# Attention phase: the final scaling of each head's output moves from the Vector engine to GpSimd, with the output stores and the Vector loop rearranged to suit

A Trainium2 kernel in raw Bass, reviewed for correctness before it was run.

## The reference

~~~python
import numpy as np
import jax
import jax.numpy as jnp
def _softmax(x, axis=-1):
    return jax.nn.softmax(x, axis=axis)
def _gelu(x):
    return jax.nn.gelu(x, approximate=True)
def _silu(x):
    return jax.nn.silu(x)
def _sigmoid(x):
    return jax.nn.sigmoid(x)
def _layernorm(x, axis=-1, eps=1e-05):
    m = jnp.mean(x, axis=axis, keepdims=True)
    v = jnp.var(x, axis=axis, keepdims=True)
    return (x - m) / jnp.sqrt(v + eps)
def _scatter_add(tgt, idx, src, axis=0):
    return tgt.at[idx].add(src)
def _segment_sum(src, seg, n):
    return jax.ops.segment_sum(src, seg, n)
kernel_name = 'mk_seq_preln_d2_jaxref_r8_b7c2e4'
def setup_inputs(seed: int=0):
    np.random.seed(seed)
    _w = jnp.asarray
    def _L0_attn_setup():
        import jax, jax.numpy as jnp
        import numpy as np
        B, T = (4, 256)
        D_MODEL = 128
        N_HEADS = 8
        HEAD_DIM = 32
        KV_LRANK = 64
        def _orthogonalize_per_head(w):
            chunks = w.reshape(N_HEADS, HEAD_DIM, D_MODEL)
            def ns(m):
                A = m @ m.T
                Bm = 1.5 * jnp.eye(HEAD_DIM, dtype=m.dtype) - 0.5 * A
                return Bm @ m
            return jax.vmap(ns)(chunks).reshape(w.shape)
        key = jax.random.key(seed)
        ks = jax.random.split(key, 6)
        def lin(k, out_dim, in_dim):
            bound = 1.0 / np.sqrt(in_dim)
            return jax.random.uniform(k, (out_dim, in_dim), jnp.float32, -bound, bound)
        Wq = _orthogonalize_per_head(lin(ks[0], N_HEADS * HEAD_DIM, D_MODEL))
        return {'x': jax.random.normal(ks[1], (B, T, D_MODEL), jnp.float32), 'Wq': Wq, 'Wkv_down': lin(ks[2], KV_LRANK, D_MODEL), 'Wk_up': lin(ks[3], N_HEADS * HEAD_DIM, KV_LRANK), 'Wv_up': lin(ks[4], N_HEADS * HEAD_DIM, KV_LRANK), 'Wo': lin(ks[5], D_MODEL, N_HEADS * HEAD_DIM)}
    _L0_attn_in = _L0_attn_setup()
    def _L0_ffn_setup():
        import jax, jax.numpy as jnp
        import numpy as np
        B, S, D, E, F = (2, 128, 128, 14, 256)
        key = jax.random.key(seed)
        k0, k1, k2, k3 = jax.random.split(key, 4)
        h = jax.random.normal(k0, (B, S, D), jnp.float32)
        gate_w = jax.random.normal(k1, (E, D), jnp.float32) * 0.02
        w1 = jax.random.normal(k2, (E, D, F), jnp.float32) * (1.0 / np.sqrt(D).astype(np.float32))
        b1 = jnp.zeros((E, F), jnp.float32)
        w2 = jax.random.normal(k3, (E, F, D), jnp.float32) * (1.0 / np.sqrt(F).astype(np.float32))
        b2 = jnp.zeros((E, D), jnp.float32)
        return {'h': h, 'gate_w': gate_w, 'w1': w1, 'b1': b1, 'w2': w2, 'b2': b2}
    _L0_ffn_in = _L0_ffn_setup()
    def _L1_attn_setup():
        import jax, jax.numpy as jnp
        import numpy as np
        D_MODEL = 128
        N_HEADS = 16
        HEAD_DIM = D_MODEL // N_HEADS
        EPS = 1e-06
        def _feature_map(t):
            return jax.nn.relu(t) + EPS
        key = jax.random.key(seed)
        ks = jax.random.split(key, 5)
        b, s = (2, 256)
        x = jax.random.normal(ks[0], (b, s, D_MODEL), dtype=jnp.float32)
        scale = 1.0 / np.sqrt(D_MODEL)
        Wq = jax.random.normal(ks[1], (D_MODEL, D_MODEL), dtype=jnp.float32) * scale
        Wk = jax.random.normal(ks[2], (D_MODEL, D_MODEL), dtype=jnp.float32) * scale
        Wv = jax.random.normal(ks[3], (D_MODEL, D_MODEL), dtype=jnp.float32) * scale
        Wo = jax.random.normal(ks[4], (D_MODEL, D_MODEL), dtype=jnp.float32) * scale
        return {'x': x, 'Wq': Wq, 'Wk': Wk, 'Wv': Wv, 'Wo': Wo}
    _L1_attn_in = _L1_attn_setup()
    def _L1_ffn_setup():
        import math
        import jax, jax.numpy as jnp
        import numpy as np
        D_MODEL = 128
        D_FF = 512
        N_EXPERTS = 8
        CAPACITY_FACTOR = 1.25
        L, B = (64, 8)
        def _route(tokens, router_w):
            T = tokens.shape[0]
            E = router_w.shape[0]
            capacity = int(math.ceil(T / E * CAPACITY_FACTOR))
            logits = tokens @ router_w.T
            probs = jax.nn.softmax(logits, axis=-1)
            top1_idx = jnp.argmax(probs, axis=-1)
            top1_prob = jnp.max(probs, axis=-1)
            order = jnp.lexsort((-top1_prob, top1_idx))
            sorted_e = top1_idx[order]
            counts = jnp.bincount(top1_idx, length=E)
            start = jnp.cumsum(counts) - counts
            pos_in_group = jnp.arange(T) - start[sorted_e]
            keep_sorted = pos_in_group < capacity
            keep = jnp.zeros((T,), bool).at[order].set(keep_sorted)
            return jnp.where(keep, top1_idx, 0).astype(jnp.int32)
        key = jax.random.key(seed)
        ks = jax.random.split(key, 6)
        s_in = 1.0 / math.sqrt(D_MODEL)
        s_ff = 1.0 / math.sqrt(D_FF)
        return {'x': jax.random.normal(ks[0], (L, B, D_MODEL), dtype=jnp.float32), 'router_w': jax.random.uniform(ks[1], (N_EXPERTS, D_MODEL), minval=-s_in, maxval=s_in), 'W1': jax.random.uniform(ks[2], (N_EXPERTS, D_MODEL, D_FF), minval=-s_in, maxval=s_in), 'b1': jax.random.uniform(ks[3], (N_EXPERTS, D_FF), minval=-s_in, maxval=s_in), 'W2': jax.random.uniform(ks[4], (N_EXPERTS, D_FF, D_MODEL), minval=-s_ff, maxval=s_ff), 'b2': jax.random.uniform(ks[5], (N_EXPERTS, D_MODEL), minval=-s_ff, maxval=s_ff)}
    _L1_ffn_in = _L1_ffn_setup()
    _d = {'L0_attn_x': _L0_attn_in['x'], 'L0_attn_Wq': _L0_attn_in['Wq'], 'L0_attn_Wkv_down': _L0_attn_in['Wkv_down'], 'L0_attn_Wk_up': _L0_attn_in['Wk_up'], 'L0_attn_Wv_up': _L0_attn_in['Wv_up'], 'L0_attn_Wo': _L0_attn_in['Wo'], 'L0_ffn_gate_w': _L0_ffn_in['gate_w'], 'L0_ffn_w1': _L0_ffn_in['w1'], 'L0_ffn_b1': _L0_ffn_in['b1'], 'L0_ffn_w2': _L0_ffn_in['w2'], 'L0_ffn_b2': _L0_ffn_in['b2'], 'L1_attn_Wq': _L1_attn_in['Wq'], 'L1_attn_Wk': _L1_attn_in['Wk'], 'L1_attn_Wv': _L1_attn_in['Wv'], 'L1_attn_Wo': _L1_attn_in['Wo'], 'L1_ffn_router_w': _L1_ffn_in['router_w'], 'L1_ffn_W1': _L1_ffn_in['W1'], 'L1_ffn_b1': _L1_ffn_in['b1'], 'L1_ffn_W2': _L1_ffn_in['W2'], 'L1_ffn_b2': _L1_ffn_in['b2']}
    _x0 = _d['L0_attn_x']
    _d['L0_attn_x'] = jax.random.normal(jax.random.fold_in(jax.random.key(seed), 1), (8, 1024, 128), dtype=_x0.dtype)
    del _x0
    return _d
def reference(L0_attn_x, L0_attn_Wq, L0_attn_Wkv_down, L0_attn_Wk_up, L0_attn_Wv_up, L0_attn_Wo, L0_ffn_gate_w, L0_ffn_w1, L0_ffn_b1, L0_ffn_w2, L0_ffn_b2, L1_attn_Wq, L1_attn_Wk, L1_attn_Wv, L1_attn_Wo, L1_ffn_router_w, L1_ffn_W1, L1_ffn_b1, L1_ffn_W2, L1_ffn_b2):
    def _L0_attn_ref(x, Wq, Wkv_down, Wk_up, Wv_up, Wo):
        import jax, jax.numpy as jnp
        import numpy as np
        B, T = (4, 256)
        D_MODEL = 128
        N_HEADS = 8
        HEAD_DIM = 32
        KV_LRANK = 64
        def _orthogonalize_per_head(w):
            chunks = w.reshape(N_HEADS, HEAD_DIM, D_MODEL)
            def ns(m):
                A = m @ m.T
                Bm = 1.5 * jnp.eye(HEAD_DIM, dtype=m.dtype) - 0.5 * A
                return Bm @ m
            return jax.vmap(ns)(chunks).reshape(w.shape)
        b, t, _ = x.shape
        q = (x @ Wq.T).reshape(b, t, N_HEADS, HEAD_DIM)
        kv_latent = x @ Wkv_down.T
        k = (kv_latent @ Wk_up.T).reshape(b, t, N_HEADS, HEAD_DIM)
        v = (kv_latent @ Wv_up.T).reshape(b, t, N_HEADS, HEAD_DIM)
        scale = HEAD_DIM ** (-0.5)
        scores = jnp.einsum('bqhd,bkhd->bhqk', q, k) * scale
        attn = jax.nn.softmax(scores, axis=-1)
        out = jnp.einsum('bhqk,bkhd->bqhd', attn, v)
        out = out.reshape(b, t, N_HEADS * HEAD_DIM)
        return out @ Wo.T
    def _L0_ffn_ref(h, gate_w, w1, b1, w2, b2):
        import jax, jax.numpy as jnp
        import numpy as np
        B, S, D, E, F = (2, 128, 128, 14, 256)
        Bb, Ss, Dd = h.shape
        x = h.reshape(Bb * Ss, Dd)
        logits = x @ gate_w.T
        probs = jax.nn.softmax(logits, axis=-1)
        top2_p, top2_i = jax.lax.top_k(probs, 2)
        w = top2_p / jnp.maximum(top2_p.sum(-1, keepdims=True), 1e-10)
        hh = jnp.einsum('nd,edf->nef', x, w1) + b1
        hh = jax.nn.gelu(hh, approximate=False)
        all_out = jnp.einsum('nef,efd->ned', hh, w2) + b2
        n = jnp.arange(x.shape[0])
        out0 = all_out[n, top2_i[:, 0]]
        out1 = all_out[n, top2_i[:, 1]]
        moe_out = w[:, 0:1] * out0 + w[:, 1:2] * out1
        result = jnp.clip(x + moe_out, -100.0, 100.0).reshape(Bb, Ss, Dd)
        return result
    def _L1_attn_ref(x, Wq, Wk, Wv, Wo):
        import jax, jax.numpy as jnp
        import numpy as np
        D_MODEL = 128
        N_HEADS = 16
        HEAD_DIM = D_MODEL // N_HEADS
        EPS = 1e-06
        def _feature_map(t):
            return jax.nn.relu(t) + EPS
        b, s, _ = x.shape
        q = (x @ Wq.T).reshape(b, s, N_HEADS, HEAD_DIM)
        k = (x @ Wk.T).reshape(b, s, N_HEADS, HEAD_DIM)
        v = (x @ Wv.T).reshape(b, s, N_HEADS, HEAD_DIM)
        q = _feature_map(q).transpose(0, 2, 1, 3)
        k = _feature_map(k).transpose(0, 2, 1, 3)
        v = v.transpose(0, 2, 1, 3)
        kv = jnp.einsum('bhsd,bhsm->bhsdm', k, v)
        kv_cum = jnp.cumsum(kv, axis=2)
        out = jnp.einsum('bhsd,bhsdm->bhsm', q, kv_cum)
        k_cum = jnp.cumsum(k, axis=2)
        z = 1.0 / (jnp.einsum('bhsd,bhsd->bhs', q, k_cum) + EPS)
        out = out * z[..., None]
        out = out.transpose(0, 2, 1, 3).reshape(b, s, D_MODEL)
        return out @ Wo.T
    def _L1_ffn_ref(x, router_w, W1, b1, W2, b2):
        import math
        import jax, jax.numpy as jnp
        import numpy as np
        D_MODEL = 128
        D_FF = 512
        N_EXPERTS = 8
        CAPACITY_FACTOR = 1.25
        L, B = (64, 8)
        def _route(tokens, router_w):
            T = tokens.shape[0]
            E = router_w.shape[0]
            capacity = int(math.ceil(T / E * CAPACITY_FACTOR))
            logits = tokens @ router_w.T
            probs = jax.nn.softmax(logits, axis=-1)
            top1_idx = jnp.argmax(probs, axis=-1)
            top1_prob = jnp.max(probs, axis=-1)
            order = jnp.lexsort((-top1_prob, top1_idx))
            sorted_e = top1_idx[order]
            counts = jnp.bincount(top1_idx, length=E)
            start = jnp.cumsum(counts) - counts
            pos_in_group = jnp.arange(T) - start[sorted_e]
            keep_sorted = pos_in_group < capacity
            keep = jnp.zeros((T,), bool).at[order].set(keep_sorted)
            return jnp.where(keep, top1_idx, 0).astype(jnp.int32)
        Lx, Bx, D = x.shape
        T = Lx * Bx
        E = router_w.shape[0]
        tokens = x.reshape(T, D)
        final_e = _route(tokens, router_w)
        out = jnp.zeros_like(tokens)
        for e in range(E):
            h = jax.nn.relu(tokens @ W1[e] + b1[e])
            y = h @ W2[e] + b2[e]
            out = out + jnp.where((final_e == e)[:, None], y, 0.0)
        return out.reshape(Lx, Bx, D)
    x = L0_attn_x
    x = x + _L0_attn_ref(_layernorm(x, axis=-1), L0_attn_Wq, L0_attn_Wkv_down, L0_attn_Wk_up, L0_attn_Wv_up, L0_attn_Wo)
    x = x + _L0_ffn_ref(_layernorm(x, axis=-1), L0_ffn_gate_w, L0_ffn_w1, L0_ffn_b1, L0_ffn_w2, L0_ffn_b2)
    x = x + _L1_attn_ref(_layernorm(x, axis=-1), L1_attn_Wq, L1_attn_Wk, L1_attn_Wv, L1_attn_Wo)
    x = x + _L1_ffn_ref(_layernorm(x, axis=-1), L1_ffn_router_w, L1_ffn_W1, L1_ffn_b1, L1_ffn_W2, L1_ffn_b2)
    return x
_drawn_inputs = setup_inputs
def setup_inputs(seed=0):
    import zlib
    import numpy as np
    out = dict(_drawn_inputs(seed))
    spreads = {'L0_ffn_b1': (0.0, 0.1), 'L0_ffn_b2': (0.0, 0.1)}
    factors = {'L1_ffn_b1': 5.535, 'L1_ffn_b2': 4.466}
    for name, (base, spread) in spreads.items():
        noise = np.random.default_rng([zlib.crc32(name.encode()), seed]).standard_normal(out[name].shape)
        drawn = base * np.exp(spread * noise) if base else spread * noise
        out[name] = jnp.asarray(drawn.astype(out[name].dtype))
    for name, factor in factors.items():
        out[name] = (out[name] * factor).astype(out[name].dtype)
    return out
~~~

## The kernel before

This version passed the check below.

Parts that the change does not touch are left out, as marked.

~~~python
from contextlib import ExitStack
import concourse.bass as bass
from concourse import mybir
F32 = mybir.dt.float32
BF16 = mybir.dt.bfloat16
F16 = mybir.dt.float16
I32 = mybir.dt.int32
U32 = mybir.dt.uint32
ALU = mybir.AluOpType
ACT = mybir.ActivationFunctionType
AX = mybir.AxisListType
P = 128
B, T, D = 8, 1024, 128
NTOK = B * T
TILES = NTOK // P
G = 4
GT = G * P
GROUPS = TILES // G
H0, DH0, LR = 8, 32, 64
HW0 = H0 * DH0
UNITS = B * H0
KT = T // P
HALF = 512
SCALE = float(DH0) ** -0.5
F16_BOUND = 2.0 ** 12
MAX_UNIT = 2.0 ** 14
# ... lines 27 to 30 left out
BT = 256
REGION = NTOK + BT
LN_EPS = 1e-5
FEAT_EPS = 1e-6
# ... lines 35 to 43 left out
def apart(eng, sem, value, passed):
    eng.wait_ge(sem, value)
    eng.sem_inc(passed, 1)
def semaphores(ctx, nc, prefix, odd):
    free = sorted(nc.free_semaphores)
    ids = iter(free[len(free) // 2:] if odd else free[:len(free) // 2])
    held = []
    def sem(name):
        held.append(nc.alloc_semaphore(f"{prefix}_{name}", num=next(ids)))
# ... lines 53 to 55 left out
def constants(nc, c):
    with ExitStack() as ctx:
        sem = semaphores(ctx, nc, "c", True)
        fill, done = sem("fill"), sem("done")
        block = ctx.enter_context(nc.Block())
        @block.gpsimd
        def _(pool):
# ... lines 63 to 67 left out
            nc.gpsimd.affine_select(out=c["ident"][:, :], in_=c["ident"][:, :], compare_op=ALU.not_equal,
                                    fill=1.0, base=0, pattern=[[-1, P]], channel_multiplier=1).then_inc(done, 1)
            nc.gpsimd.affine_select(out=c["tri"][:, :], in_=c["tri"][:, :], compare_op=ALU.is_ge,
                                    fill=0.0, base=0, pattern=[[1, P]], channel_multiplier=-1).then_inc(done, 1)
            nc.gpsimd.affine_select(out=c["stri"][:, :], in_=c["stri"][:, :], compare_op=ALU.is_gt,
                                    fill=0.0, base=0, pattern=[[1, P]], channel_multiplier=-1).then_inc(done, 1)
            nc.gpsimd.iota(c["iota"][:, :], pattern=[[1, 128]], base=0, channel_multiplier=0,
                           allow_small_or_imprecise_dtypes=True).then_inc(done, 1)
            pool.wait_ge(done, 4)
def project(nc, c, X, x_in, w, q2, k2, v0, ESCALE):
    with ExitStack() as ctx:
        def sb(name, shape, dt=F32):
            return ctx.enter_context(nc.sbuf_tensor(name, shape, dt))
# ... lines 81 to 92 left out
        p_xT = ctx.enter_context(nc.psum_tensor("pj_pxT", [P, GT], F32))
        p_lat = ctx.enter_context(nc.psum_tensor("pj_plat", [P, GT], F32))
        p_qk = ctx.enter_context(nc.psum_tensor("pj_pqk", [P, 4, GT], F32))
        p_v = ctx.enter_context(nc.psum_tensor("pj_pv", [P, G, HW0], F32))
# ... lines 97 to 109 left out
        def exists(g):
            return not isinstance(number(g), int) or 0 <= number(g) < GROUPS
        def from_first(eng, sem, value):
            if not (isinstance(value, int) and value <= 0):
                eng.wait_ge(sem, value)
        def groups(eng, iteration, first=-2):
            for g in range(first, 2):
                iteration((g // 2, g % 2))
            with eng.Fori(0, B - 3) as r:
                for i in range(2):
                    iteration((r + 1, i))
# ... lines 121 to 125 left out
        def _(sp):
            def load(g):
                sp.dma_start(x_of(g), x_v[:, bass.ds(number(g), 1)].rearrange("p o t d -> p (o t) d")).then_inc(x_arrived[g[1]], 16)
            def store(g, part, plane, ready, sent, s, dram):
                b, i = g
                apart(sp, ready, 2 * number(g) + s + 1, passed)
# ... lines 132 to 134 left out
            def iteration(g):
# ... lines 136 to 138 left out
                if exists(g):
                    for s, dram in ((0, q2), (1, k2)):
                        store(g, 0, hi, hi_d, hi_out, s, dram)
                        store(g, 1, lo, lo_d, lo_out, s, dram)
                    if g[1] == 1:
                        apart(sp, v_d, number(g) + 1, passed)
# ... lines 145 to 196 left out
        def _(act):
            def high(g, s):
# ... lines 199 to 201 left out
                nc.scalar.copy(hi[:, 2 * s:2 * s + 2, :], p_qk[:, 2 * s:2 * s + 2, :]).then_inc(hi_d, 1)
            def normalise(g):
                n = number(g)
                apart(act, rstd_d, 2 * n + 2, passed)
# ... lines 206 to 210 left out
            def iteration(g):
# ... lines 212 to 225 left out
                if exists(after(g, 2)):
                    normalise(after(g, 2))
            act.wait_ge(bounds_d, 4)
            nc.scalar.activation(bound[:, 0:2], bound[:, 0:2], ACT.Sqrt).then_inc(bound_root, 1)
# ... lines 230 to 311 left out
SLOTS = 4
TURN = 5
SCORES = 2 * KT
RING = SCORES + 1
SCORE_BANKS = tuple(i % 3 for i in range(SLOTS * SCORES - 4)) + (0, 1, 0, 2)
MAX_BANKS = tuple(i % 3 for i in range(SLOTS * RING))
def last_use(banks, i):
    return next(d for d in range(1, len(banks)) if banks[i - d] == banks[i])
POOL_SUMS = (1, 2, 3, 4, 5)
def attend(nc, c, q2, k2, v0, o0, inv0, W0, w, ESCALE):
    with ExitStack() as ctx:
        def sb(name, shape, dt=F32):
            return ctx.enter_context(nc.sbuf_tensor(name, shape, dt))
        sem = semaphores(ctx, nc, "at", True)
        KA, KB = 3 * DH0, 3 * DH0 + 2
        Q = T // 4
        qa = [sb(f"qa{s}", [KB, T], F16) for s in range(SLOTS)]
        ka = [sb(f"ka{s}", [KB, T], F16) for s in range(SLOTS)]
        v = [sb(f"vh{s}", [P, KT, DH0]) for s in range(SLOTS)]
        probs = [sb(f"probs{k}", [P, T]) for k in range(KT)]
        sum_p = [sb(f"sum_p{i}", [P, T]) for i in range(2)]
        halfmax, rowmax = [sb(f"halfmax{i}", [P, KT, 2]) for i in range(2)], sb("rowmax", [P, KT])
        max_hi, max_lo = (sb(n, [KT, P], F16) for n in ("max_hi", "max_lo"))
        od = [sb(f"od{s}", [P, 2, Q]) for s in range(SLOTS)]
        few = [sb(f"few{i}", [P, KT]) for i in range(2)]
        inv = [sb(f"inverse{i}", [P, Q]) for i in range(2)]
        ot = [sb(f"ot{i}", [P, Q]) for i in range(2)]
        p_s = [ctx.enter_context(nc.psum_tensor(f"p_s{i}", [P, HALF], F32)) for i in range(3)]
        p_m = [ctx.enter_context(nc.psum_tensor(f"p_m{i}", [P, HALF], F32)) for i in range(3)]
        p_o = [ctx.enter_context(nc.psum_tensor(f"p_o{i}", [P, 2, Q], F32)) for i in range(2)]
        operands_in = [sem(f"operands_in{s}") for s in range(SLOTS)]
        o_out = [sem(f"o_out{i}") for i in range(2)]
        weights_in = sem("weights_in")
        few_in, inv_stored, inv_in = (sem(n) for n in ("few_in", "inv_stored", "inv_in"))
        (ones_d, max_scores, max_read, max_row, max_T, max_parts, max_hi_d, max_in, scores,
         probs_d, pv_d, sum_p_d, den_d, od_d, inv_d, o_d, passed) = (
            sem(f"{n}") for n in ("ones", "max_scores", "max_read", "max_row", "max_T",
                                     "max_parts", "max_hi_d", "max_in", "scores", "probs", "pv",
                                     "sum_p", "den", "od", "inv", "o", "passed"))
        PV0, O0, OD0, INV0, DEN0, SP0, ONE = SLOTS * KT, SLOTS, 2, 2, 3, len(POOL_SUMS) + 1, 1
        LOADS, LAST = 5, UNITS // SLOTS - 1
        block = ctx.enter_context(nc.Block())
        def after(r, s, n=1):
            return (r, s + n) if s + n < SLOTS else (r + 1, s + n - SLOTS)
        def before(r, s):
            return (r, s - 1) if s else (r - 1, SLOTS - 1)
        def exists(r, s, n=0):
            r, s = after(r, s, n)
            return not isinstance(r, int) or r <= LAST
        def load(sp, r, s):
            u = r * SLOTS + s
            if not (isinstance(r, int) and r == 0):
                apart(sp, pv_d, PV0 + (u - SLOTS + 1) * KT, passed)
            def parts(dram, which):
                return dram[which, bass.ds(u, 1)].rearrange("a o d t -> (o d) a t")
            sp.dma_start(qa[s][0:2 * DH0, :], parts(q2, slice(0, 1)).broadcast_to([DH0, 2, T])).then_inc(operands_in[s], 16)
            sp.dma_start(ka[s][0:2 * DH0, :], parts(k2, slice(0, 2))).then_inc(operands_in[s], 16)
            sp.dma_start(qa[s][2 * DH0:KA, :], q2[1, bass.ds(u, 1)].rearrange("o d t -> (o d) t")).then_inc(operands_in[s], 16)
            sp.dma_start(ka[s][2 * DH0:KA, :], k2[0, bass.ds(u, 1)].rearrange("o d t -> (o d) t")).then_inc(operands_in[s], 16)
            sp.dma_start(v[s][:, :, :].rearrange("p k d -> p (k d)"),
                         v0[bass.ds(u, 1)].rearrange("o p x -> (o p) x")).then_inc(operands_in[s], 16)
        def rows_of_maxima(sp, r, s):
            apart(sp, max_parts, ONE + r * SLOTS + s + 1, passed)
            sp.dma_start(qa[s][KA:KA + 1, :], max_hi[:, :]).then_inc(max_in, 16)
            sp.dma_start(qa[s][KA + 1:KB, :], max_lo[:, :]).then_inc(max_in, 16)
        def store(sp, r, s):
            u = r * SLOTS + s
            apart(sp, o_d, O0 + u + 1, passed)
            sp.dma_start(o0[bass.ds(u, 1)].rearrange("o d (j q) -> (o j) d q", j=4), ot[s % 2][:, :]).then_inc(o_out[s % 2], 16)
        def gather_sums(sp, r, s):
            u = r * SLOTS + s
            apart(sp, od_d, OD0 + u + 1, passed)
            apart(sp, inv_d, INV0 + u - 1, passed)
            sp.dma_start(few[s % 2][:, :], od[s][0:P:DH0, 1, :]).then_inc(few_in, 16)
        def spread_inverses(sp, r, s):
            u = r * SLOTS + s
            apart(sp, inv_d, INV0 + u + 1, passed)
            sp.dma_start(inv0[bass.ds(u, 1)].rearrange("o (p e) -> (o p) e", p=P), few[s % 2][:, :]).then_inc(inv_stored, 16)
            apart(sp, inv_stored, ONE + (u + 1) * 16, passed)
            apart(sp, o_d, O0 + u - 1, passed)
            sp.dma_start(inv[s % 2][:, :], inv0[bass.ds(u, 1)].rearrange("o (j q) -> (o j) q", j=4).unsqueeze(1)
                         .broadcast_to([4, DH0, Q])).then_inc(inv_in, 16)
        @block.sync
        def _(sp):
            for sm in (max_parts, max_in, few_in, inv_stored, inv_in, *o_out):
                sp.sem_inc(sm, ONE)
            for s in range(SLOTS):
                load(sp, 0, s)
            rows_of_maxima(sp, 0, 0)
            rows_of_maxima(sp, 0, 1)
            W = row_width(F0)
            for e in range(E0):
                sp.dma_start(W0[:, e, 0:W], w["weights0"][e]).then_inc(weights_in, 16)
            sp.dma_start(W0[:, :, W:W + D], w["b2"].unsqueeze(0).broadcast_to([P, E0, D])).then_inc(weights_in, 16)
            def segment(r, s):
                if exists(r, s, 2):
                    rows_of_maxima(sp, *after(r, s, 2))
                if not (isinstance(r, int) and r == 0 and s == 0):
                    store(sp, *before(r, s))
                if not (isinstance(r, int) and r == LAST):
                    load(sp, r + 1, s)
                gather_sums(sp, r, s)
                spread_inverses(sp, r, s)
            for s in range(SLOTS):
                segment(0, s)
            with sp.Fori(1, LAST) as r:
                for s in range(SLOTS):
                    segment(r, s)
            for s in range(SLOTS):
                segment(LAST, s)
            store(sp, LAST, SLOTS - 1)
            for out_s in o_out:
                sp.wait_ge(out_s, ONE + UNITS // 2 * 16)
            sp.wait_ge(weights_in, (E0 + 1) * 16)
        @block.gpsimd
        def _(pool):
            for s in range(SLOTS):
                nc.gpsimd.memset(ka[s][KA:KB, :], MAX_UNIT).then_inc(ones_d, 1)
            pool.sem_inc(sum_p_d, SP0)
            with pool.Fori(0, UNITS // SLOTS) as r:
                for s in range(SLOTS):
                    u = r * SLOTS + s
                    pool.wait_ge(den_d, DEN0 + u - 1)
                    for n, k in enumerate(POOL_SUMS):
                        pool.wait_ge(probs_d, u * SCORES + 2 * k + 2)
                        if n:
                            pool.wait_ge(sum_p_d, SP0 + u * len(POOL_SUMS) + n)
                        nc.gpsimd.tensor_tensor(sum_p[s % 2][:, :], (sum_p[s % 2] if n else probs[0])[:, :],
                                                probs[k][:, :], ALU.add).then_inc(sum_p_d, 1)
        def max_place(s, n):
            return s * RING + (n if n < TURN else n + 1)
        def max_bank(s, n):
            return p_m[MAX_BANKS[max_place(s, n)]]
        def turn_place(s):
            return (s + 1) % SLOTS * RING + TURN
        def turn_bank(s):
            return p_m[MAX_BANKS[turn_place(s)]]
        def max_bank_read(pe, u, place):
            at = place % RING - last_use(MAX_BANKS, place)
            ago, at = (1, at + RING) if at < 0 else (0, at)
            first = isinstance(u, int) and u == ago - 1
            if at == TURN:
                if not (first or (isinstance(u, int) and u == ago)):
                    pe.wait_ge(max_parts, ONE + u - ago)
            elif not first:
                pe.wait_ge(max_read, (u - ago) * SCORES + (at if at < TURN else at - 1) + 1)
        def max_half(pe, r, s, n):
            u = r * SLOTS + s
            if n == 0:
                pe.wait_ge(operands_in[s], (r + 1) * LOADS * 16)
            max_bank_read(pe, u, max_place(s, n))
            nc.tensor.matmul(max_bank(s, n)[:, :], qa[s][0:KA, (n // 2) * P:(n // 2 + 1) * P],
                             ka[s][0:KA, (n % 2) * HALF:(n % 2 + 1) * HALF], start=True, stop=True).then_inc(max_scores, 1)
# ... lines 465 to 470 left out
        def score_bank(s, k, h):
            return p_s[SCORE_BANKS[s * SCORES + 2 * k + h]]
        def score(pe, r, s, k, h):
            u = r * SLOTS + s
            if k == 0 and h == 0:
                pe.wait_ge(max_in, ONE + (u + 1) * 32)
            read = u * SCORES + 2 * k + h - last_use(SCORE_BANKS, s * SCORES + 2 * k + h) + 1
            if not (isinstance(read, int) and read <= 0):
                pe.wait_ge(probs_d, read)
            cols, q = slice(k * P, (k + 1) * P), slice(h * HALF, (h + 1) * HALF)
            nc.tensor.matmul(score_bank(s, k, h)[:, :], ka[s][:, cols], qa[s][:, q], start=True, stop=True).then_inc(scores, 1)
# ... lines 482 to 486 left out
        def values(pe, r, s, k):
            u = r * SLOTS + s
            pe.wait_ge(probs_d, u * SCORES + 2 * k + 2)
            if k == 0:
                pe.wait_ge(od_d, OD0 + u - 1)
            spread(pe, s, 0, v[s][:, k, :], probs[k], k == 0, k == KT - 1).then_inc(pv_d, 1)
        def denominators(pe, r, s):
            u = r * SLOTS + s
            pe.wait_ge(sum_p_d, SP0 + (u + 1) * len(POOL_SUMS))
            spread(pe, s, 1, c["ones"][:, 0:DH0], sum_p[s % 2], False, False)
            for k in range(len(POOL_SUMS) + 1, KT):
                last = spread(pe, s, 1, c["ones"][:, 0:DH0], probs[k], False, k == KT - 1)
            last.then_inc(den_d, 1)
        def key_tiles(pe, r, s, k):
            n = 2 * k
            for i in (k + 2, k + 3):
                nxt = (r, s, i) if i < KT else (*after(r, s), i - KT)
                for h in range(2):
                    if exists(*nxt[:2]):
# ... lines 506 to 520 left out
        def _(pe):
            pe.sem_inc(pv_d, PV0)
            pe.sem_inc(den_d, DEN0)
            pe.wait_ge(ones_d, SLOTS)
            for n in range(2 * KT):
# ... lines 526 to 533 left out
            key_tiles(pe, 0, 0, 0)
            with pe.Fori(0, LAST) as r:
                for s in range(SLOTS):
                    rest_of_head(pe, r, s)
            for s in range(SLOTS):
                rest_of_head(pe, LAST, s)
        @block.scalar
        def _(act):
            def keep_outputs(r, s):
                u = r * SLOTS + s
                act.wait_ge(den_d, DEN0 + u + 1)
                act.wait_ge(o_d, O0 + u - SLOTS + 1)
                nc.scalar.copy(od[s][:, :, :], p_o[s % 2][:, :, :]).then_inc(od_d, 1)
            def head(r, s):
                u = r * SLOTS + s
                for k in range(KT):
                    if k == SLOTS and not (isinstance(u, int) and u == 0):
                        keep_outputs(*before(r, s))
                    act.wait_ge(pv_d, PV0 + (u - 1) * KT + k + 1)
                    if k > len(POOL_SUMS):
                        act.wait_ge(den_d, DEN0 + u)
                    else:
                        act.wait_ge(sum_p_d, SP0 + (u - 1) * len(POOL_SUMS) + 1 + (POOL_SUMS.index(k) if k else 0))
                    for h in range(2):
                        act.wait_ge(scores, u * SCORES + 2 * k + h + 1)
                        nc.scalar.activation(probs[k][:, h * HALF:(h + 1) * HALF], score_bank(s, k, h)[:, :], ACT.Exp,
                                             scale=ESCALE[:, 0:1]).then_inc(probs_d, 1)
            act.sem_inc(od_d, OD0)
            for s in range(SLOTS):
                head(0, s)
            with act.Fori(1, UNITS // SLOTS) as r:
                for s in range(SLOTS):
                    head(r, s)
            keep_outputs(LAST, SLOTS - 1)
        def half_max(dve, r, s, n):
            u = r * SLOTS + s
            dve.wait_ge(max_scores, u * 2 * KT + n + 1)
            nc.vector.reduce_max(halfmax[s % 2][:, n // 2, n % 2:n % 2 + 1], max_bank(s, n)[:, :], AX.X).then_inc(max_read, 1)
        def row_maxima(dve, r, s):
            u = r * SLOTS + s
            dve.wait_ge(max_read, (u + 1) * 2 * KT)
            nc.vector.reduce_max(rowmax[:, :], halfmax[s % 2][:, :, :], AX.X).then_inc(max_row, 1)
        def split_maxima(dve, r, s):
            u = r * SLOTS + s
            dve.wait_ge(max_T, u + 1)
            dve.wait_ge(max_in, ONE + u * 32)
            nc.vector.tensor_scalar(max_hi[:, :], turn_bank(s)[0:KT, 0:P], -1.0 / MAX_UNIT, None, ALU.mult).then_inc(max_hi_d, 1)
            dve.wait_ge(max_hi_d, u + 1)
            nc.vector.scalar_tensor_tensor(out=max_lo[:, :], in0=turn_bank(s)[0:KT, 0:P], scalar=-1.0 / MAX_UNIT,
                                           in1=max_hi[:, :], op0=ALU.mult, op1=ALU.subtract).then_inc(max_parts, 1)
        def invert(dve, r, s):
            u = r * SLOTS + s
            dve.wait_ge(few_in, ONE + (u + 1) * 16)
            nc.vector.reciprocal(few[s % 2][:, :], few[s % 2][:, :]).then_inc(inv_d, 1)
        def normalise(dve, r, s):
            u = r * SLOTS + s
            dve.wait_ge(inv_in, ONE + (u + 1) * 16)
            dve.wait_ge(o_out[s % 2], ONE + (r * (SLOTS // 2) + s // 2) * 16)
            nc.vector.tensor_tensor(ot[s % 2][:, :], od[s][:, 0, :], inv[s % 2][:, :], ALU.mult).then_inc(o_d, 1)
        @block.vector
        def _(dve):
            dve.sem_inc(o_d, O0)
            dve.sem_inc(inv_d, INV0)
            def segment(r, s, last=None, done=None):
                ahead, coming = after(r, s, 2), after(r, s)
                if exists(*coming):
                    row_maxima(dve, *coming)
                for n in range(2 * KT):
                    if n == TURN and exists(*coming):
                        split_maxima(dve, *coming)
                    if exists(*ahead):
                        half_max(dve, *ahead, n)
                    if done is not None and n == 8:
                        normalise(dve, *done)
                    if last is not None and n == 14:
                        invert(dve, *last)
            for n in range(2 * KT):
                half_max(dve, 0, 0, n)
            row_maxima(dve, 0, 0)
            for n in range(2 * KT):
                if n == TURN:
                    split_maxima(dve, 0, 0)
                half_max(dve, 0, 1, n)
            segment(0, 0)
            segment(0, 1, (0, 0))
            for s in range(1, SLOTS):
                segment(*after(0, s), (0, s), (0, s - 1))
            with dve.Fori(1, LAST) as r:
                for s in range(SLOTS):
                    segment(*after(r, s), (r, s), before(r, s))
            for s in range(1, SLOTS):
                segment(LAST, s, (LAST, s - 1), before(LAST, s - 1))
            normalise(dve, LAST, SLOTS - 2)
            invert(dve, LAST, SLOTS - 1)
            normalise(dve, LAST, SLOTS - 1)
def block_table(nc, dve, c, count, experts, blocks, tabs, done, n0):
    n = [n0]
    def step(ins):
        ins.then_inc(done, 1)
        n[0] += 1
        dve.wait_ge(done, n[0])
    R = NTOK // BT
    region = tabs["region"]
    step(nc.vector.tensor_scalar(region[:, :], c["iota"][:, 0:experts], float(REGION), None, ALU.mult))
    step(nc.vector.tensor_tensor(tabs["tail"][:, :], region[:, :], count, ALU.add))
    cmp, used, upto, zero = tabs["cmp"], tabs["used"], tabs["upto"], tabs["zero"]
    ge, past, first, live = tabs["ge"], tabs["past"], tabs["first"], tabs["live"]
    step(nc.vector.memset(zero[:, :], 0.0))
    step(nc.vector.tensor_scalar(cmp[:, 0:R], c["iota"][:, 0:R], float(BT), None, ALU.mult))
    step(nc.vector.tensor_tensor(ge[:, 0:experts * R].rearrange("p (e r) -> p e r", r=R),
                                 count.unsqueeze(2).broadcast_to([P, experts, R]),
                                 cmp[:, 0:R].unsqueeze(1).broadcast_to([P, experts, R]), ALU.is_gt))
    step(nc.vector.tensor_reduce(used[:, :], ge[:, 0:experts * R].rearrange("p (e r) -> p e r", r=R), AX.X, ALU.add))
    step(nc.vector.tensor_tensor_scan(upto[:, :], used[:, :], zero[:, :], 0.0, ALU.add, ALU.add))
    je = ge[:, 0:blocks * experts].rearrange("p (j e) -> p j e", e=experts)
    shape = [P, blocks, experts]
    step(nc.vector.tensor_tensor(je, c["iota"][:, 0:blocks].unsqueeze(2).broadcast_to(shape),
                                 upto[:, :].unsqueeze(1).broadcast_to(shape), ALU.is_ge))
    step(nc.vector.tensor_reduce(past[:, :], je, AX.X, ALU.add))
# ... lines 653 to 658 left out
    step(nc.vector.tensor_scalar(tabs["expert"][:, :], past[:, :], float(experts - 1), None, ALU.min))
def find_rows(nc, dve, tabs, experts, SLOT, done):
    def step(n, ins):
        ins.then_inc(done, 1)
        dve.wait_ge(done, n)
    region, used, upto = tabs["region"], tabs["used"], tabs["upto"]
    slotf, over, jump = tabs["slotf"], tabs["over"], tabs["jump"]
# ... lines 666 to 677 left out
TAIL_STEPS = 2
def tables(ctx, nc, name, choices, experts):
# ... lines 680 to 683 left out
    tabs = {n: ctx.enter_context(nc.sbuf_tensor(f"{name}_{n}", [P, w], F32)) for n, w in wide.items()}
    tabs["over"] = ctx.enter_context(nc.sbuf_tensor(f"{name}_over", [P, slots, experts - 1], F32))
    for n, w in (("row", blocks), ("expert", blocks), ("tail", experts)):
        tabs[n] = ctx.enter_context(nc.sbuf_tensor(f"{name}_{n}", [P, w], I32))
# ... lines 688 to 696 left out
def route2(nc, c, X, XN, GATE, SLOT, tabs, w, o0, xs):
    with ExitStack() as ctx:
        def sb(name, shape, dt=F32):
            return ctx.enter_context(nc.sbuf_tensor(f"r2_{name}", shape, dt))
        sem = semaphores(ctx, nc, "r2", False)
        def ps(name, shape):
            return ctx.enter_context(nc.psum_tensor(f"r2_{name}", shape, F32))
        R = 4
# ... lines 705 to 739 left out
        def exists(g):
            return not isinstance(number(g), int) or 0 <= number(g) < GROUPS
        def from_first(eng, sem, value):
            if not (isinstance(value, int) and value <= 0):
                eng.wait_ge(sem, value)
        def groups(eng, iteration):
            for g in range(3):
                iteration((0, g))
            with eng.Fori(0, GROUPS // R - 1) as r:
                for m in range(3, 3 + R):
                    iteration((r + m // R, m % R))
# ... lines 751 to 755 left out
        def _(sp):
            def load(g):
                n, i = number(g), g[1] % 2
                if not (isinstance(n, int) and n < 2):
                    apart(sp, y_d, n - 1, passed)
                for cc in range(2):
                    b = g[0] * (R // 2) + g[1] // 2
                    sp.dma_start(oT[i][:, cc, :], o0[bass.ds(b * H0 + cc * 4, 4), :, i * GT:(i + 1) * GT]
                                 .rearrange("h d t -> (h d) t")).then_inc(oT_in[i], 16)
            groups(sp, lambda g: load(g) if exists(g) else None)
            sp.wait_ge(zeros_d, 3)
            zero_surplus(sp, xs, lambda n: zeros[:, :, :], E0, surplus_of(2, E0), surplus_out)
# ... lines 768 to 817 left out
        def _(act):
            def normalise(g):
                n, s = number(g), g[1]
                apart(act, rstd_d, 2 * n + 2, passed)
# ... lines 822 to 827 left out
            def iteration(g):
                n, before = number(g), after(g, -1)
                if exists(before):
                    normalise(before)
                    act.wait_ge(pxT_d, n)
                    from_first(act, gate_d, n - 1)
# ... lines 834 to 843 left out
            act.dma_start(wg[:, :], w["gateT"]).then_inc(w_in, 16)
            act.sem_inc(kept_d, KEPT0)
            groups(act, iteration)
            act.wait_ge(tabs_d, 1 + TAIL_STEPS)
# ... lines 848 to 850 left out
        def _(dve):
# ... lines 852 to 888 left out
            def choose(g):
# ... lines 890 to 894 left out
                step(nc.vector.tensor_tensor(prob[:, :, :], prob[:, :, :], total[:, :].unsqueeze(2).broadcast_to([P, G, E0]), ALU.mult))
                dve.sem_inc(passed, 1)
                for t in range(G):
                    last = nc.vector.max(best[:, t, :], prob[:, t, :])
                step(last)
                dve.sem_inc(passed, 1)
                for t in range(G):
                    last = nc.vector.max_index(at[:, t, :], best[:, t, :], prob[:, t, :])
# ... lines 903 to 929 left out
            def iteration(g):
                before, choosing = after(g, -1), after(g, -2)
                leading = isinstance(number(choosing), int) and number(choosing) == 0
                if exists(before):
                    scales(before)
# ... lines 935 to 940 left out
                if exists(before):
                    shift_logits(before)
                if exists(choosing) and not leading:
                    find_slots(choosing)
            nc.vector.tensor_scalar(start[:, :], c["iota"][:, 0:E0], float(REGION), None, ALU.mult).then_inc(zeros_d, 1)
# ... lines 946 to 957 left out
        def _(pool):
# ... lines 959 to 965 left out
            def iteration(g):
# ... lines 967 to 969 left out
                if exists((q, s)):
                    apart(pool, rows_out[s], (q + 1) * G * 2 * 16, sent)
            pool.sem_inc(sent, SENT0)
            groups(pool, iteration)
            pool.wait_ge(rows_out[R - 1], GROUPS // R * G * 2 * 16)
def experts(nc, c, name, odd, E, F, act_fn, tabs, blocks, surplus, weights, xs, ys, named):
    with ExitStack() as ctx:
        def sb(n, shape, dt=F32):
            return ctx.enter_context(nc.sbuf_tensor(f"{name}_{n}", shape, dt))
        sem = semaphores(ctx, nc, name, odd)
        def ps(n, shape):
            return ctx.enter_context(nc.psum_tensor(f"{name}_{n}", shape, F32))
        AHEAD = 4
        NF, NT = F // P, BT // P
        W = row_width(F)
# ... lines 985 to 1054 left out
        def take(eng, j, s, q):
# ... lines 1056 to 1058 left out
            eng.tensor_copy(wb[s][:, :], weights[:, bass.ds(e, 1), :].rearrange("p o w -> p (o w)")).then_inc(taken, 1)
        def store(eng, j, s, q):
            if named:
                apart(eng, y_d, Y0 + j + 1, passed)
# ... lines 1063 to 1140 left out
def linear(nc, c, X, XN, GATE, SLOT, BESTP, HOT, W1, w, ys):
    with ExitStack() as ctx:
        def sb(name, shape, dt=F32):
            return ctx.enter_context(nc.sbuf_tensor(f"ln_{name}", shape, dt))
        sem = semaphores(ctx, nc, "ln", False)
        def ps(name, shape):
            return ctx.enter_context(nc.psum_tensor(f"ln_{name}", shape, F32))
# ... lines 1148 to 1168 left out
        S = {n: sem(n) for n in (
# ... lines 1170 to 1202 left out
        def _(sp):
            for dst, src in ((wqkv, w["WqkvT"]), (wo, w["Wo1T"]), (wr, w["routerT"])):
                sp.dma_start(dst[:, :], src).then_inc(S["w_in"], 16)
            W = row_width(F1)
# ... lines 1207 to 1284 left out
        def _(pe):
            def turned(src, done):
                for t in range(G):
                    mm = nc.tensor.transpose(p_T[:, t * P:(t + 1) * P], src[:, t, :], c["ident"][:, :])
                mm.then_inc(done, 1)
            def project_tile(g, t):
                n = tile_number(g, t)
# ... lines 1292 to 1325 left out
            def turn_output(g):
                n = number(g)
                pe.wait_ge(S["o"], n * G + G)
                pe.wait_ge(S["qT"], min(n * G + G + 1, NTOK // P) if isinstance(n, int) else n * G + G + 1)
                turned(o, S["poT"])
            def output_rows(g):
# ... lines 1332 to 1342 left out
            def turn_second(g):
                n = number(g)
                tiles = (n + 2) * G
                pe.wait_ge(S["qT"], min(tiles, NTOK // P) if isinstance(n, int) else tiles)
                pe.wait_ge(S["xn_c"], n + 1)
                turned(xn["c"], S["pxT_c"])
# ... lines 1349 to 1380 left out
        def _(act):
# ... lines 1382 to 1412 left out
            def exps(g):
                act.wait_ge(S["shift"], number(g) + 1)
                nc.scalar.activation(prob[:, :, :], prob[:, :, :], ACT.Exp).then_inc(S["exp"], 1)
            def normalise(g, k):
                n = number(g)
                apart(act, S[f"rstd_{k}"], 2 * n + 2, passed)
# ... lines 1419 to 1454 left out
        def _(dve):
# ... lines 1456 to 1564 left out
            ROUTER = 7
# ... lines 1566 to 1592 left out
BITS = 27
def capacity(nc, c, X, XN, BESTP, HOT, tabs, xs):
    with ExitStack() as ctx:
        def sb(name, shape, dt=F32):
            return ctx.enter_context(nc.sbuf_tensor(f"cp_{name}", shape, dt))
        sem = semaphores(ctx, nc, "cp", True)
        ET = [P, E1, TILES]
# ... lines 1600 to 1602 left out
        SPLIT = P // E1
        PER = NTOK // SPLIT
# ... lines 1605 to 1609 left out
        R = 4
# ... lines 1611 to 1613 left out
        p_count = ctx.enter_context(nc.psum_tensor("cp_p_count", [P, 512], F32))
        p_turned = ctx.enter_context(nc.psum_tensor("cp_p_turned", [P, E1 // 2, P], F32))
        p_rank = ctx.enter_context(nc.psum_tensor("cp_p_rank", [P, E1, TILES], F32))
        p_tiles = ctx.enter_context(nc.psum_tensor("cp_p_tiles", [P, E1, TILES], F32))
# ... lines 1618 to 1646 left out
        def _(dve):
# ... lines 1648 to 1663 left out
            for k in range(BITS):
                bit = 2.0 ** -(k + 1)
                nc.vector.tensor_scalar(above[:, :], probs[:, :], trial[:, :], None, ALU.is_ge, ALU.add, accum_out=part[:, :]).then_inc(tried, 1)
                step(nc.vector.tensor_scalar(base[:, :], trial[:, :], -0.5 * bit if k + 1 < BITS else -bit, None, ALU.add))
                dve.wait_ge(total_d, k + 1)
# ... lines 1669 to 1700 left out
        def _(sp):
            sp.wait_ge(turned_d, 1)
            for e in range(E1):
                rows = turned[(e % 2) * TILES:(e % 2 + 1) * TILES, e // 2, :]
                sp.dma_start(probs[e * SPLIT:(e + 1) * SPLIT, :].rearrange("g (t p) -> g t p", p=P), rows).then_inc(probs_in, 16)
            sp.wait_ge(tokens_d, 3)
            zero_surplus(sp, xs, lambda n: zeros[:, E1 + n], E1, surplus_of(1, E1), surplus_out)
# ... lines 1708 to 1762 left out
def program(nc, a, out, upto=99):
    with ExitStack() as ctx:
        def sb(n, shape, dt=F32):
            return ctx.enter_context(nc.sbuf_tensor(n, shape, dt))
        def dram(n, shape, dt=F32):
            return nc.dram_tensor(n, shape, dt, kind="Internal").ap()
        c = {n: sb(f"c_{n}", [P, P]) for n in ("ident", "tri", "stri", "ones", "iota")}
        X = sb("X", [P, TILES * D])
        WALL = sb("WALL", [P, max(E0 * (row_width(F0) + D), E1 * (row_width(F1) + D))])
        W0 = WALL[:, 0:E0 * (row_width(F0) + D)].rearrange("p (e w) -> p e w", e=E0)
        W1 = WALL[:, 0:E1 * (row_width(F1) + D)].rearrange("p (e w) -> p e w", e=E1)
        GATE, SLOT = sb("GATE", [P, TILES * 2]), sb("SLOT", [P, TILES * 2], I32)
        q2, k2 = dram("q2", [2, UNITS, DH0, T], F16), dram("k2", [2, UNITS, DH0, T], F16)
        ESCALE = sb("ESCALE", [P, 1])
# ... lines 1777 to 1781 left out
        BESTP, HOT = sb("BESTP", [P, TILES]), sb("HOT", [P, E1, TILES])
# ... lines 1783 to 1788 left out
        XN = sb("XN", [P, TILES * D])
# ... lines 1790 to 1799 left out
def layout(d):
    import numpy as np
    t = lambda a: np.ascontiguousarray(np.swapaxes(a, -1, -2))
    def expert_rows(w1, b1, w2):
        E = w1.shape[0]
# ... lines 1805 to 1813 left out
def kernel(**inputs):
# ... lines 1815 to 1819 left out
    a = {k: nc.dram_tensor(f"in_{k}", v.shape, mybir.dt.from_np(v.dtype), kind="ExternalInput").ap()
         for k, v in arrays.items()}
    out = nc.dram_tensor("out_0", (B, T, D), F32, kind="ExternalOutput").ap()
# ... lines 1823 to 1826 left out
~~~

## The change

The Vector engine already carries the row maxima of every unit, so the multiply of `od` by the spread inverses is given to GpSimd, which in each head otherwise only sums probability tiles. `normalise` for unit u-2 is placed after the second sum of unit u, so the inverses have had time to come back through DRAM. The stores in the sync stream move one unit later to match. The Vector loop loses its special first trips and runs from 0.

~~~diff
--- before.py
+++ after.py
@@ -352,10 +352,10 @@
         LOADS, LAST = 5, UNITS // SLOTS - 1
         block = ctx.enter_context(nc.Block())
         def after(r, s, n=1):
             return (r, s + n) if s + n < SLOTS else (r + 1, s + n - SLOTS)
-        def before(r, s):
-            return (r, s - 1) if s else (r - 1, SLOTS - 1)
+        def before(r, s, n=1):
+            return (r, s - n) if s >= n else (r - 1, s - n + SLOTS)
         def exists(r, s, n=0):
             r, s = after(r, s, n)
             return not isinstance(r, int) or r <= LAST
         def load(sp, r, s):
@@ -405,10 +405,10 @@
             sp.dma_start(W0[:, :, W:W + D], w["b2"].unsqueeze(0).broadcast_to([P, E0, D])).then_inc(weights_in, 16)
             def segment(r, s):
                 if exists(r, s, 2):
                     rows_of_maxima(sp, *after(r, s, 2))
-                if not (isinstance(r, int) and r == 0 and s == 0):
-                    store(sp, *before(r, s))
+                if not (isinstance(r, int) and r == 0 and s < 2):
+                    store(sp, *before(r, s, 2))
                 if not (isinstance(r, int) and r == LAST):
                     load(sp, r + 1, s)
                 gather_sums(sp, r, s)
                 spread_inverses(sp, r, s)
@@ -418,27 +418,42 @@
                 for s in range(SLOTS):
                     segment(r, s)
             for s in range(SLOTS):
                 segment(LAST, s)
-            store(sp, LAST, SLOTS - 1)
+            for s in (SLOTS - 2, SLOTS - 1):
+                store(sp, LAST, s)
             for out_s in o_out:
                 sp.wait_ge(out_s, ONE + UNITS // 2 * 16)
             sp.wait_ge(weights_in, (E0 + 1) * 16)
         @block.gpsimd
         def _(pool):
             for s in range(SLOTS):
                 nc.gpsimd.memset(ka[s][KA:KB, :], MAX_UNIT).then_inc(ones_d, 1)
             pool.sem_inc(sum_p_d, SP0)
-            with pool.Fori(0, UNITS // SLOTS) as r:
+            pool.sem_inc(o_d, O0)
+            def normalise(r, s):
+                u = r * SLOTS + s
+                pool.wait_ge(inv_in, ONE + (u + 1) * 16)
+                pool.wait_ge(o_out[s % 2], ONE + (r * (SLOTS // 2) + s // 2) * 16)
+                nc.gpsimd.tensor_tensor(ot[s % 2][:, :], od[s][:, 0, :], inv[s % 2][:, :], ALU.mult).then_inc(o_d, 1)
+            def head(r, s):
+                u = r * SLOTS + s
+                pool.wait_ge(den_d, DEN0 + u - 1)
+                for n, k in enumerate(POOL_SUMS):
+                    pool.wait_ge(probs_d, u * SCORES + 2 * k + 2)
+                    if n:
+                        pool.wait_ge(sum_p_d, SP0 + u * len(POOL_SUMS) + n)
+                    nc.gpsimd.tensor_tensor(sum_p[s % 2][:, :], (sum_p[s % 2] if n else probs[0])[:, :],
+                                            probs[k][:, :], ALU.add).then_inc(sum_p_d, 1)
+                    if n == 1 and not (isinstance(r, int) and r == 0 and s < 2):
+                        normalise(*before(r, s, 2))
+            for s in range(SLOTS):
+                head(0, s)
+            with pool.Fori(1, UNITS // SLOTS) as r:
                 for s in range(SLOTS):
-                    u = r * SLOTS + s
-                    pool.wait_ge(den_d, DEN0 + u - 1)
-                    for n, k in enumerate(POOL_SUMS):
-                        pool.wait_ge(probs_d, u * SCORES + 2 * k + 2)
-                        if n:
-                            pool.wait_ge(sum_p_d, SP0 + u * len(POOL_SUMS) + n)
-                        nc.gpsimd.tensor_tensor(sum_p[s % 2][:, :], (sum_p[s % 2] if n else probs[0])[:, :],
-                                                probs[k][:, :], ALU.add).then_inc(sum_p_d, 1)
+                    head(r, s)
+            for s in (SLOTS - 2, SLOTS - 1):
+                normalise(LAST, s)
         def max_place(s, n):
             return s * RING + (n if n < TURN else n + 1)
         def max_bank(s, n):
             return p_m[MAX_BANKS[max_place(s, n)]]
@@ -584,28 +599,20 @@
         def invert(dve, r, s):
             u = r * SLOTS + s
             dve.wait_ge(few_in, ONE + (u + 1) * 16)
             nc.vector.reciprocal(few[s % 2][:, :], few[s % 2][:, :]).then_inc(inv_d, 1)
-        def normalise(dve, r, s):
-            u = r * SLOTS + s
-            dve.wait_ge(inv_in, ONE + (u + 1) * 16)
-            dve.wait_ge(o_out[s % 2], ONE + (r * (SLOTS // 2) + s // 2) * 16)
-            nc.vector.tensor_tensor(ot[s % 2][:, :], od[s][:, 0, :], inv[s % 2][:, :], ALU.mult).then_inc(o_d, 1)
         @block.vector
         def _(dve):
-            dve.sem_inc(o_d, O0)
             dve.sem_inc(inv_d, INV0)
-            def segment(r, s, last=None, done=None):
+            def segment(r, s, last=None):
                 ahead, coming = after(r, s, 2), after(r, s)
                 if exists(*coming):
                     row_maxima(dve, *coming)
                 for n in range(2 * KT):
                     if n == TURN and exists(*coming):
                         split_maxima(dve, *coming)
                     if exists(*ahead):
                         half_max(dve, *ahead, n)
-                    if done is not None and n == 8:
-                        normalise(dve, *done)
                     if last is not None and n == 14:
                         invert(dve, *last)
             for n in range(2 * KT):
                 half_max(dve, 0, 0, n)
@@ -614,19 +621,14 @@
                 if n == TURN:
                     split_maxima(dve, 0, 0)
                 half_max(dve, 0, 1, n)
             segment(0, 0)
-            segment(0, 1, (0, 0))
+            with dve.Fori(0, LAST) as r:
+                for s in range(SLOTS):
+                    segment(*after(r, s), (r, s))
             for s in range(1, SLOTS):
-                segment(*after(0, s), (0, s), (0, s - 1))
-            with dve.Fori(1, LAST) as r:
-                for s in range(SLOTS):
-                    segment(*after(r, s), (r, s), before(r, s))
-            for s in range(1, SLOTS):
-                segment(LAST, s, (LAST, s - 1), before(LAST, s - 1))
-            normalise(dve, LAST, SLOTS - 2)
+                segment(LAST, s, (LAST, s - 1))
             invert(dve, LAST, SLOTS - 1)
-            normalise(dve, LAST, SLOTS - 1)
 def block_table(nc, dve, c, count, experts, blocks, tabs, done, n0):
     n = [n0]
     def step(ins):
         ins.then_inc(done, 1)
~~~

## The check

The check is the build for the chip, then a run in the instruction-level simulator with its race detector on. The run must end, and the outputs must be finite and agree with the reference within bounds. The ways it can end:

A. it passes
B. a data race: two accesses to the same memory (SBUF, PSUM or DRAM) that nothing orders, a PSUM bank conflict among them
C. a semaphore race: a wait that different increments can meet, or an increment or clear that is not ordered with a wait and can change what the wait sees
D. deadlock or hang: instructions wait on each other for ever, whether the build finds the cycle, the simulator stops, or the run times out
E. NaN or inf turns up in an output or on the way
F. wrong values: finite, but they differ from the reference by more than the check allows
G. a read of memory that was never written or still holds another tile's data, or an access out of bounds
H. the build refuses the kernel: no space, an operand or instruction that the hardware rules do not allow, or a check of the builder such as low-precision accumulation
I. the chip stops the program with an error

## The review, before the run

Units are numbered u = 4r + s, from 0 to 63.

**Trip coverage.**
- GpSimd `head(0, s)` skips `normalise` for s < 2. `before(r, s, 2)` gives (r-1, 2), (r-1, 3), (r, 0), (r, 1). With the two tail calls, every unit is normalised once.
- The sync engine stores u-2 in segment u and units 62 and 63 at the end. That is 32 stores per parity, matching `ONE + UNITS // 2 * 16`.
- The Vector `Fori(0, LAST)` covers segments 1 to 60, and the tail covers 61 to 63. None of its helpers has a special case for integer u, so rolling r = 0 into the loop is safe.

**`o_d`.** GpSimd now makes both the initial `sem_inc(o_d, O0)` and every later increment, so one in-order engine feeds it. `keep_outputs(u)` waits for `O0 + u - 3`, so `normalise(u-4)` is done before `od[s]` is overwritten. Safe.

**`ot` and `o_out`.** `normalise(u)` waits for u//2 stores of its parity, so store u-2 has left `ot[s % 2]`. Store u is issued only after `normalise(u)`, so each `o_out` semaphore has one DMA in flight. Safe.

**`inv` buffer reuse.** `spread_inverses(u)` waits `apart(sp, o_d, O0 + u - 1, passed)`, so `normalise(u-2)` has read `inv[s % 2]` before it is rewritten. Safe.

**Deadlock.** GpSimd in head u blocks on `inv_in` for u-2. That needs `invert(u-2)`, in Vector segment u-1, and sync segment u-2. These need GpSimd only through head u-1 and `normalise(u-4)`. No cycle found.

**Operands.** `od[s][:, 0, :]`, `inv` and `ot` are SBUF float32 operands of [128, 256], legal for a GpSimd `tensor_tensor`. The arithmetic is unchanged. The sum chain still waits on `sum_p_d` around the inserted multiply.

**`inv_in`: the place that deserves the least trust.** Every `spread_inverses(u)` DMA adds 16 to this one semaphore. Its only waiter is `normalise(u)`, at `ONE + (u + 1) * 16`. The count identifies DMA u only if DMA u+1 cannot be incrementing before that wait has passed or all 16 increments of DMA u have arrived.

Before the change two paths ensured this:
- Vector ran `normalise(u)` at n == 8 of segment u+2 and `invert(u+1)` at n == 14 of the same segment. The sync engine needs that `inv_d` before it sends DMA u+1.
- Sync segment u+1 also ran `store(u)` before its `spread_inverses`, and that store waits for `normalise(u)` through `o_d`.

Both paths are gone. Before DMA u+1, the sync engine now waits for these, among others:
- `store(u-1)`, which proves `normalise(u-1)`.
- `inv_d` for u+1. The Vector engine no longer observes `inv_in`.
- `inv_stored` for u+1.
- `o_d >= O0 + u`, which again proves only `normalise(u-1)`.

The indirect routes do not help. `od_d` for u+1 needs the denominators of u+1, hence GpSimd head u+1, which contains `normalise(u-1)`. `normalise(u)` lies in head u+2. Its later sums first gate the exponentials of unit u+3 at k = 3, and the visible code gives `invert(u+1)` no dependence on those.

For u = 0, the wait is `inv_in >= 17`. Nothing orders DMA 1 after it, so 15 increments from DMA 0 and one from DMA 1 can satisfy it while part of `inv[0]` is still stale. The Trainium skill's page "DMA: Bandwidth & Descriptors" says a DMA's engines finish independently, that completion is not FIFO per issuing engine, and that two in-flight DMAs sharing a semaphore can meet a wait early.

About one head's work separates the two DMAs, so simulated values would probably be right. An ordering check should still object. `o_out` and `operands_in` are already split per buffer, whereas `inv_in` is not. A pair `inv_in[s % 2]` would be sound, because DMA u+2 does wait for `normalise(u)`.

The main doubt is whether the detector treats DMAs issued from one queue as ordered incrementers, or reports this as a data race on `inv`.

Chances: A 0.19, B 0.08, C 0.65, D 0.04, E 0.01, F 0.01, G 0.01, H 0.01, I 0.00.

Forecast: C.

## The result

The version failed with a semaphore race.

~~~text
SemaphoreRace: SP (I-1273) increments semaphore 187:at_inv_in from 17 to 33 and is not ordered after Pool (I-1715)'s wait for it >= 17, which can be met by SP (I-1249) (incremented it to 17) and also by this update: on hardware the wait may pass after either.
~~~

## The repair

A later version passed the same check. Against the failing version:

~~~diff
--- before.py
+++ after.py
@@ -336,19 +336,20 @@
         few = [sb(f"few{i}", [P, KT]) for i in range(2)]
         inv = [sb(f"inverse{i}", [P, Q]) for i in range(2)]
         ot = [sb(f"ot{i}", [P, Q]) for i in range(2)]
         p_s = [ctx.enter_context(nc.psum_tensor(f"p_s{i}", [P, HALF], F32)) for i in range(3)]
         p_m = [ctx.enter_context(nc.psum_tensor(f"p_m{i}", [P, HALF], F32)) for i in range(3)]
         p_o = [ctx.enter_context(nc.psum_tensor(f"p_o{i}", [P, 2, Q], F32)) for i in range(2)]
         operands_in = [sem(f"operands_in{s}") for s in range(SLOTS)]
         o_out = [sem(f"o_out{i}") for i in range(2)]
         weights_in = sem("weights_in")
-        few_in, inv_stored, inv_in = (sem(n) for n in ("few_in", "inv_stored", "inv_in"))
+        few_in, inv_stored = (sem(n) for n in ("few_in", "inv_stored"))
+        inv_in = [sem(f"inv_in{i}") for i in range(2)]
         (ones_d, max_scores, max_read, max_row, max_T, max_parts, max_hi_d, max_in, scores,
          probs_d, pv_d, sum_p_d, den_d, od_d, inv_d, o_d, passed) = (
             sem(f"{n}") for n in ("ones", "max_scores", "max_read", "max_row", "max_T",
                                      "max_parts", "max_hi_d", "max_in", "scores", "probs", "pv",
                                      "sum_p", "den", "od", "inv", "o", "passed"))
         PV0, O0, OD0, INV0, DEN0, SP0, ONE = SLOTS * KT, SLOTS, 2, 2, 3, len(POOL_SUMS) + 1, 1
         LOADS, LAST = 5, UNITS // SLOTS - 1
         block = ctx.enter_context(nc.Block())
         def after(r, s, n=1):
@@ -384,22 +385,22 @@
             apart(sp, inv_d, INV0 + u - 1, passed)
             sp.dma_start(few[s % 2][:, :], od[s][0:P:DH0, 1, :]).then_inc(few_in, 16)
         def spread_inverses(sp, r, s):
             u = r * SLOTS + s
             apart(sp, inv_d, INV0 + u + 1, passed)
             sp.dma_start(inv0[bass.ds(u, 1)].rearrange("o (p e) -> (o p) e", p=P), few[s % 2][:, :]).then_inc(inv_stored, 16)
             apart(sp, inv_stored, ONE + (u + 1) * 16, passed)
             apart(sp, o_d, O0 + u - 1, passed)
             sp.dma_start(inv[s % 2][:, :], inv0[bass.ds(u, 1)].rearrange("o (j q) -> (o j) q", j=4).unsqueeze(1)
-                         .broadcast_to([4, DH0, Q])).then_inc(inv_in, 16)
+                         .broadcast_to([4, DH0, Q])).then_inc(inv_in[s % 2], 16)
         @block.sync
         def _(sp):
-            for sm in (max_parts, max_in, few_in, inv_stored, inv_in, *o_out):
+            for sm in (max_parts, max_in, few_in, inv_stored, *inv_in, *o_out):
                 sp.sem_inc(sm, ONE)
             for s in range(SLOTS):
                 load(sp, 0, s)
             rows_of_maxima(sp, 0, 0)
             rows_of_maxima(sp, 0, 1)
             W = row_width(F0)
             for e in range(E0):
                 sp.dma_start(W0[:, e, 0:W], w["weights0"][e]).then_inc(weights_in, 16)
             sp.dma_start(W0[:, :, W:W + D], w["b2"].unsqueeze(0).broadcast_to([P, E0, D])).then_inc(weights_in, 16)
@@ -426,19 +427,19 @@
             sp.wait_ge(weights_in, (E0 + 1) * 16)
         @block.gpsimd
         def _(pool):
             for s in range(SLOTS):
                 nc.gpsimd.memset(ka[s][KA:KB, :], MAX_UNIT).then_inc(ones_d, 1)
             pool.sem_inc(sum_p_d, SP0)
             pool.sem_inc(o_d, O0)
             def normalise(r, s):
                 u = r * SLOTS + s
-                pool.wait_ge(inv_in, ONE + (u + 1) * 16)
+                pool.wait_ge(inv_in[s % 2], ONE + (r * (SLOTS // 2) + s // 2 + 1) * 16)
                 pool.wait_ge(o_out[s % 2], ONE + (r * (SLOTS // 2) + s // 2) * 16)
                 nc.gpsimd.tensor_tensor(ot[s % 2][:, :], od[s][:, 0, :], inv[s % 2][:, :], ALU.mult).then_inc(o_d, 1)
             def head(r, s):
                 u = r * SLOTS + s
                 pool.wait_ge(den_d, DEN0 + u - 1)
                 for n, k in enumerate(POOL_SUMS):
                     pool.wait_ge(probs_d, u * SCORES + 2 * k + 2)
                     if n:
                         pool.wait_ge(sum_p_d, SP0 + u * len(POOL_SUMS) + n)
~~~

## Why

The fault is in the semaphore `inv_in`. Each `spread_inverses(u)` ends with a DMA that adds 16 to it, and `normalise(u)` waits on it for `ONE + (u + 1) * 16`. If DMA u+1 can be incrementing that shared semaphore before the wait has passed and before all 16 increments of DMA u have arrived, the count alone does not show that DMA u has finished.

**The numbers in the message.** The sync stream first gives `inv_in` its `ONE`, so it starts at 1.
- The DMA for unit 0 takes it to 17, and the DMA for unit 1 takes it from 17 to 33. These are SP (I-1249) and SP (I-1273).
- The Pool wait for 17 is `ONE + (0 + 1) * 16`, so it belongs to `normalise(0, 0)`. GpSimd reaches it in `head(0, 2)`, because `before(0, 2, 2)` is (0, 0).

**What stands before the DMA for unit 1 in the failing version.** The relevant sync waits in `segment(0, 1)` are these:
- The store is skipped by `if not (isinstance(r, int) and r == 0 and s < 2)`.
- `gather_sums` waits on `od_d` and `inv_d`.
- `spread_inverses` waits on `inv_d`, on `inv_stored`, and on `apart(sp, o_d, O0 + u - 1, passed)`. With u = 1 that last wait is for `O0`, which GpSimd's initial `pool.sem_inc(o_d, O0)` meets alone.

None of these follows GpSimd's wait for 17. For a general unit v, the `o_d` wait before DMA v proves `normalise(v-2)`, and the new `store(sp, *before(r, s, 2))` proves the same. What has to be proved is that the wait in `normalise(v-1)` has passed, or that all 16 increments of DMA v-1 have arrived.

**What ordered it before.** Two paths did, and the change removed both.
- Sync segment v ran `store(sp, *before(r, s))` before its `spread_inverses`. That store waits for `o_d` at `O0 + v`, which means `normalise(v-1)` is done.
- The Vector engine ran `normalise(dve, *done)` at `n == 8` and `invert(dve, *last)` at `n == 14` of one segment, with `done` one unit behind `last`. The sync engine's wait on `inv_d` therefore also followed the `inv_in` wait.

The multiply moved to another engine and the store moved one unit later, but `inv_in` stayed a single semaphore.

**The repair.** It makes `inv_in` a pair indexed by `s % 2`. The next increment of `inv_in[s % 2]` after DMA u is now DMA u+2. The sync engine issues that one only after `apart(sp, o_d, O0 + u - 1, passed)`, which for unit u+2 asks for `O0 + u + 1`. `o_d` reaches that value only when `normalise(u)` has finished, and so has passed its wait.

The new count, `ONE + (r * (SLOTS // 2) + s // 2 + 1) * 16`, is `ONE` plus 16 for each DMA of that parity up to and including u. For unit 0 it is still 17, and only DMA 0 can meet it.

This is a cure. The wait now identifies its DMA, and the `inv` buffers already alternated by the same parity. The declaration, the indexed `then_inc`, the `*inv_in` in the loop that adds `ONE`, and the new wait are all parts of the split. No line of the repair is unrelated.

**What is not settled.** The tool reported one pair of DMAs. By the code the same gap recurs at later units, but no message shows those. Part of the tensor engine's stream is left out, so the absence of an indirect order through it rests on the tool's verdict.

## On a chip

The Trainium skill's page "DMA: Bandwidth & Descriptors" says that two DMAs in flight on one semaphore can let a wait pass before the first has landed, which here would let `normalise` read stale bytes of `inv`. The same page says that a DMA's semaphore increment lands only after every earlier write from its SDMA engine, so if the `inv_stored` DMA for unit 1 ran on all 16 engines, the wait on it would mean that DMA 0 had landed before DMA 1 was issued. Harm therefore looks unlikely here but is not excluded, and no chip run is shown.

## The review in hindsight

The review forecast C and named the semaphore, the unit and the missing order. The deciding step was to list waits before DMA u+1 and ask which `normalise` each one proves: "`o_d >= O0 + u`, which again proves only `normalise(u-1)`". It also recovered the two orderings that the old code had, the store and the shared Vector segment, and showed that both were gone. The numbers it worked for unit 0, a wait for 17 with DMA 1 unordered, are those in the tool's message. The repair it proposed, `inv_in[s % 2]`, is the one that passed.

One point was left unfinished. The case of "15 increments from DMA 0 and one from DMA 1" was offered as a route to stale data without weighing the `inv_stored` wait that stands between the two DMAs. That bears on harm on a chip.

## What to carry to other kernels

When a consumer moves to another engine, or a store moves to a later trip, list again what kept the next DMA on the same semaphore behind the consumer's wait. That order may have come only from the old placement of the work. For each DMA semaphore on which a wait takes less than all the increments, check that the first increment beyond its count follows that wait, or follows another wait that shows the counted ones landed; a wait that protects a double buffer may prove only u-1 or older. If the buffers alternate, giving each its own semaphore can let the buffer-reuse wait order the counts as well; check that this wait does follow the consumer's wait on the same semaphore.
